# A change to a kernel

A Trainium2 kernel in Tile. Each change is traced through the code before it is run; then its result is given, and at the end why.

## The inputs

The reference program's inputs, by name, type and shape:

~~~text
L0_attn_hidden_states: float32 [16, 256, 128]
L0_attn_Wq: float32 [128, 128]
L0_attn_Wk: float32 [128, 128]
L0_attn_Wv: float32 [128, 128]
L0_attn_conv_q: float32 [128, 4]
L0_attn_conv_k: float32 [128, 4]
L0_attn_conv_v: float32 [128, 4]
L0_attn_Wb: float32 [4, 128]
L0_attn_Wmix: float32 [4, 128]
L0_attn_norm_w: float32 [32]
L0_attn_Wo: float32 [128, 128]
L0_ffn_Wq: float32 [128, 128]
L0_ffn_bq: float32 [128]
L0_ffn_Wk: float32 [128, 128]
L0_ffn_bk: float32 [128]
L0_ffn_Wv: float32 [128, 128]
L0_ffn_bv: float32 [128]
L0_ffn_Wo: float32 [128, 128]
L0_ffn_bo: float32 [128]
L0_ffn_gW: float32 [128, 8]
L0_ffn_gb: float32 [8]
L0_ffn_W1: float32 [8, 128, 256]
L0_ffn_b1: float32 [8, 256]
L0_ffn_W2: float32 [8, 256, 128]
L0_ffn_b2: float32 [8, 128]
L0_ffn_ln1_g: float32 [128]
L0_ffn_ln1_b: float32 [128]
L0_ffn_ln2_g: float32 [128]
L0_ffn_ln2_b: float32 [128]
L1_attn_w_in: float32 [128, 512]
L1_attn_conv_w: float32 [256, 1, 4]
L1_attn_conv_b: float32 [256]
L1_attn_w_B: float32 [256, 16]
L1_attn_w_C: float32 [16, 256]
L1_attn_w_out: float32 [256, 128]
L1_ffn_Wg: float32 [8, 128]
L1_ffn_W1: float32 [8, 256, 128]
L1_ffn_W2: float32 [8, 128, 256]
L1_ffn_W3: float32 [8, 256, 128]
L2_attn_w1: float32 [128, 128]
L2_attn_w2: float32 [128, 128]
L2_attn_v: float32 [128, 1]
L2_ffn_centroids: float32 [8, 128]
L2_ffn_ln_g: float32 [128]
L2_ffn_ln_b: float32 [128]
L2_ffn_w1: float32 [8, 128, 512]
L2_ffn_b1: float32 [8, 512]
L2_ffn_w2: float32 [8, 512, 128]
L2_ffn_b2: float32 [8, 128]
L3_attn_pos_embed: float32 [4, 256, 128]
L3_attn_W_Q: float32 [16, 128, 64]
L3_attn_b_Q: float32 [16, 64]
L3_attn_W_K: float32 [16, 128, 64]
L3_attn_b_K: float32 [16, 64]
L3_attn_W_V: float32 [16, 128, 64]
L3_attn_b_V: float32 [16, 64]
L3_attn_W_O: float32 [16, 64, 128]
L3_attn_b_O: float32 [128]
L3_ffn_gate_w: float32 [6, 128]
L3_ffn_gate_b: float32 [6]
L3_ffn_ew1: float32 [6, 128, 128]
L3_ffn_ew2: float32 [6, 128, 128]
L3_ffn_ew3: float32 [6, 128, 128]
L3_ffn_fc1: float32 [128, 128]
L3_ffn_fc2: float32 [128, 128]
L3_ffn_fc3: float32 [128, 128]
~~~

## The kernel

This version passes the check below. Parts that the changes do not touch are left out, as marked.

~~~python
from contextlib import ExitStack, contextmanager
import numpy as np
import concourse.bass as bass
import concourse.tile as tile
from concourse import mybir
from concourse.ap import dram_disjoint_views
FP = mybir.dt.float32
FR = mybir.dt.float32r
HP = mybir.dt.float16
I32 = mybir.dt.int32
AF = mybir.ActivationFunctionType
ALU = mybir.AluOpType
AX = mybir.AxisListType
PSUM = bass.MemoryType.PSUM
P = 128
# ... lines 16 to 124 left out
def rsqrt(K, pool, x, n, eps, scale=1.0, tag="rs"):
# ... lines 126 to 138 left out
def load(K, pool, name, shape=None, eng=None, tag=None):
# ... lines 140 to 147 left out
def load_split(K, pool, name, scale=WS, cols=None):
# ... lines 149 to 159 left out
def split(K, pool, t, name, scale=WS, out=None):
    nc = K.nc
    hi, lo = out or tuple(pool.tile(list(t.shape), HP, name=name + n) for n in ("_hi", "_lo"))
    nc.scalar.activation(hi, t, AF.Copy, scale=scale)
    nc.vector.scalar_tensor_tensor(lo, t, scale, hi, ALU.mult, ALU.subtract)
    return hi, lo
def cut(w, s):
    return w[0][:, s], w[1][:, s]
def mm3(K, out, l, r, start=True, stop=True, place=False):
# ... lines 169 to 174 left out
    for m in i if place else ():
        in_place(K, m)
def bank(K, lane=None):
    K.turn += 1
    if lane is None:
        lane = K.lane[K.turn % len(K.lane)]
    return K.ps.tile([P, 512], FP, name=f"ps{lane}", bufs=K.banks[lane])
@contextmanager
def lane(K, *lanes):
    old, K.lane = K.lane, lanes
    yield
    K.lane = old
def lanes(K, es, *n):
    K.ps = es.enter_context(K.tc.tile_pool(name=f"psum{K.turn}", bufs=1, space=PSUM))
    K.banks, K.lane = n, (0, 1)
# ... lines 190 to 194 left out
        st = pool.tile([P, 6], FP, name=tag + "st")
# ... lines 196 to 212 left out
def x_normal(K, out, x, ln, blk, n=0, eng=None):
# ... lines 214 to 220 left out
def ln_rows(K, wk, x, g, b, tag, eng=None):
# ... lines 222 to 227 left out
def transposed_parts(K, pool, x, tag, bufs=None, place=False):
# ... lines 229 to 231 left out
    for j in range(n):
        i = nc.tensor.transpose(ps[:, 128 * j : 128 * j + 128], x[:, j, :], K.ident)
        if place:
            in_place(K, i)
# ... lines 236 to 248 left out
class Dispatch:
    def __init__(self, K, es, E, name):
        nc = K.nc
        self.K, self.E = K, E
        p = es.enter_context(K.tc.tile_pool(name=name, bufs=1))
        self.wk = es.enter_context(K.tc.tile_pool(name=name + "w", bufs=2))
# ... lines 255 to 268 left out
    def scatter(self, rows, idx):
        self.K.nc.gpsimd.indirect_dma_start(
            out=self.views[self.nv], out_offset=bass.IndirectOffsetOnAxis(ap=idx, axis=0), in_=rows, in_offset=None
        )
        self.nv += 1
    def choose(self, L, sel):
        K, wk = self.K, self.wk
# ... lines 276 to 282 left out
        for s in range(2):
            nc.vector.tensor_tensor(eq, L, bc(m8[:, :, s : s + 1]), ALU.is_equal)
            if s:
                nc.vector.tensor_tensor(eq, eq, sel[:, 0], ALU.subtract)
            nc.vector.tensor_tensor(eq, eq, K.iota.unsqueeze(1).to_broadcast([P, 4, 8]), ALU.mult)
            nc.vector.tensor_reduce(ix.rearrange("p n a -> p (n a)"), eq, AX.X, ALU.max)
            nc.vector.tensor_tensor(sel[:, s], eq, bc(ix), ALU.is_equal)
        return m8
    def place(self, blk, sel, rows):
        K, wk, E = self.K, self.wk, self.E
        nc = K.nc
        both = wk.tile([P, 4, E], HP, name="both")
        nc.vector.tensor_tensor(both, sel[:, 0, :, 0:E], sel[:, 1, :, 0:E], ALU.add)
# ... lines 296 to 310 left out
        nc.vector.tensor_tensor(
            pf, sel[:, :, :, 0:E], self.eix.unsqueeze(1).unsqueeze(1).to_broadcast([P, 2, 4, E]), ALU.mult
        )
        nc.vector.tensor_reduce(self.ex[:, :, js], pf, AX.X, ALU.add)
        nc.vector.tensor_tensor(pf, sel[:, :, :, 0:E], base[:, 0:4].unsqueeze(1).to_broadcast([P, 2, 4, E]), ALU.mult)
# ... lines 316 to 322 left out
        K, E = self.K, self.E
# ... lines 324 to 373 left out
    def tile(self, wk, t):
        nc = self.K.nc
        r = nc.sync.value_load(self.tab[0:1, 0, t : t + 1], min_val=0, max_val=self.E * CAP)
        x = wk.tile([P, 2, D], FP, name="mt_x", bufs=3)
        nc.sync.dma_start(x, rows_of(self.XD[bass.ds(r, 256), :]))
        return x
# ... lines 380 to 385 left out
        K = self.K
# ... lines 387 to 401 left out
class Delta:
    CS = 4096.0
    def __init__(self, K, es):
        nc, tc = K.nc, K.tc
        self.K = K
# ... lines 407 to 409 left out
        with tc.tile_pool(name="l0tap", bufs=2) as tp:
            w = load(K, tp, "l0_wqkv")
            for k, (hi, lo) in enumerate(self.taps):
# ... lines 413 to 415 left out
                nc.scalar.activation(hi, c, AF.Copy)
                nc.vector.tensor_tensor(lo, c, hi, ALU.subtract)
        self.wk = es.enter_context(tc.tile_pool(name="l0wk", bufs=1))
# ... lines 419 to 439 left out
    def prepare(self, half, xn, G):
        K, wk = self.K, self.wk
# ... lines 442 to 448 left out
        for i in range(3):
# ... lines 450 to 460 left out
            yield
# ... lines 462 to 470 left out
        yield
# ... lines 472 to 481 left out
        yield
# ... lines 483 to 486 left out
        yield
        for b in range(2):
# ... lines 489 to 499 left out
            yield
# ... lines 501 to 506 left out
            yield
# ... lines 508 to 512 left out
            yield
    def solve(self, G):
        K, wk = self.K, self.wk
# ... lines 516 to 518 left out
        for j in range(1, 31):
# ... lines 520 to 525 left out
            if j % 2 == 0:
                yield
        nc.vector.transpose(G.AT, A)
    def product(self, blocks, eng, rhs):
        K = self.K
# ... lines 531 to 536 left out
    def finish1(self, G, F):
        K, wk = self.K, self.wk
# ... lines 539 to 548 left out
        yield
    def finish2(self, G, F):
        K, wk = self.K, self.wk
# ... lines 552 to 561 left out
        yield
    def finish3(self, G, F):
        K, wk = self.K, self.wk
# ... lines 565 to 574 left out
        yield
# ... lines 576 to 578 left out
        for n in range(1, 7):
# ... lines 580 to 582 left out
            yield
# ... lines 584 to 587 left out
        yield
    def finish5(self, G, F):
        K, wk = self.K, self.wk
# ... lines 591 to 596 left out
        yield
# ... lines 598 to 605 left out
        yield
    def finish6(self, G, F):
        K, wk = self.K, self.wk
# ... lines 609 to 616 left out
        yield
    def begin(self, G, XNT):
        K, wk = self.K, self.wk
# ... lines 620 to 622 left out
        for half in range(2):
# ... lines 624 to 626 left out
            in_place(K, i)
            yield from self.prepare(half, xn, G)
        yield from self.solve(G)
    def finish(self, G):
# ... lines 631 to 634 left out
        for t in range(4 + len(stages) - 1):
            for i in reversed(range(len(stages))):
                if 0 <= t - i < 4:
                    yield from stages[i](G, F[t - i])
    def run(self, XNT):
        G = [Ctx() for _ in range(4)]
        for g in range(4):
            G[g].g = g
            yield from self.begin(G[g], XNT)
            if g:
                yield from self.finish(G[g - 1])
        yield from self.finish(G[3])
def in_place(K, i):
    if K.mark:
        K.tc.add_manual_dep(i.ins, K.mark, K.after, reason="keeps its place beside other work")
class Beside:
    def __init__(self, K, pieces, lane):
        self.K, self.pieces, self.lane, self.n, self.done = K, pieces, lane, 0, False
    def until(self, n):
        while self.n < n and not self.done:
            with lane(self.K, self.lane):
                self.done = next(self.pieces, self) is self
            self.n += 1
class Attn0:
    def __init__(self, K, es, vec):
        nc = K.nc
        self.K = K
        self.vec = vec
        wp = es.enter_context(K.tc.tile_pool(name="l0fw", bufs=1))
        self.wk = es.enter_context(K.tc.tile_pool(name="l0f", bufs=2))
# ... lines 665 to 701 left out
        K, wk = self.K, self.wk
# ... lines 703 to 714 left out
        K = self.K
        C.q = self.wk.tile([P, 4, 512], HP, name="stk")
# ... lines 717 to 719 left out
        K = self.K
# ... lines 721 to 734 left out
        K, wk = self.K, self.wk
# ... lines 736 to 806 left out
    def out(self, b, z, xr):
        K, wk = self.K, self.wk
        nc = K.nc
        for qt in range(2):
            p2 = bank(K)
            nc.tensor.transpose(p2[:, 0:128], z[:, qt], K.ident)
            zT = wk.tile([P, 128], FP, name="zT")
            nc.scalar.activation(zT, p2[:, 0:128], AF.Copy)
            nc.tensor.matmul(p2[:, 128:256], zT, self.o, start=True, stop=True)
            nc.vector.tensor_tensor(xr[:, 2 * b + qt, :], xr[:, 2 * b + qt, :], p2[:, 128:256], ALU.add)
    def run(self, enter, first, done, beside):
        K, wk = self.K, self.wk
# ... lines 819 to 821 left out
        for blk in range(NB):
            C = Ctx()
# ... lines 824 to 841 left out
        for t, _, f, on in sorted(plan, key=lambda e: e[:2]):
            beside(t)
            with lane(K, on):
                f()
    def gates(self, blk, dsp, x1, keep):
        K, wk = self.K, self.wk
# ... lines 848 to 858 left out
        sel = wk.tile([P, 2, 4, 8], FP, name="sel")
        m8 = dsp.choose(L, sel)
# ... lines 861 to 868 left out
        nc.vector.tensor_tensor(ew, sel, E.unsqueeze(1).to_broadcast([P, 2, 4, 8]), ALU.mult)
# ... lines 870 to 873 left out
        dsp.place(blk, sel, x1)
# ... lines 875 to 885 left out
def l0_experts(K, es, dsp, dr):
    nc = K.nc
    wp = es.enter_context(K.tc.tile_pool(name="l0e", bufs=1))
    wk = es.enter_context(K.tc.tile_pool(name="l0ew", bufs=2))
# ... lines 890 to 895 left out
    def enter(t):
        dr.until(n + 4 * t)
# ... lines 898 to 926 left out
def layer0(K, stages):
    nc, tc = K.nc, K.tc
    xd = K.ap["x"]
    XNT = K.nc.dram_tensor("xnt0_d", [NB, P, 1024], HP, kind="Internal").ap()
# ... lines 931 to 933 left out
    with ExitStack() as es:
        lanes(K, es, 3, 2, 0, 1, 1, 1)
        st = es.enter_context(tc.tile_pool(name="l0st", bufs=1))
# ... lines 937 to 943 left out
        with lane(K, 0):
            with ExitStack() as ea:
# ... lines 946 to 967 left out
                at.run(enter, first, done, lambda t: dr.until((t - 10) * 0.9))
            with ExitStack() as ee, lane(K, 0, 1):
# ... lines 970 to 972 left out
        with lane(K, 0):
            for blk in range(NB):
                rows = K.X[:, 4 * blk : 4 * blk + 4, :]
                nc.sync.dma_start(rows, blk_rows(KD, blk))
                dr.until(dr.n + 12)
# ... lines 978 to 980 left out
        dr.until(10000)
# ... lines 982 to 1003 left out
def onehot_slots(K, wk, lo, hi, name="oh"):
# ... lines 1005 to 1007 left out
    nc.vector.tensor_scalar(a, K.slot16, lo, None, ALU.is_ge)
    nc.vector.tensor_scalar(b, K.slot16, hi, None, ALU.is_ge)
    nc.vector.tensor_tensor(a, a, b, ALU.subtract)
    return a
def l1_route(K, st, wk, XNT, mx):
# ... lines 1013 to 1035 left out
    vi = V.bitcast(I32)
    nc.vector.tensor_scalar(key, vi, 31, -(1 << 31), ALU.arith_shift_right, ALU.bitwise_or)
    nc.vector.tensor_tensor(key, key, vi, ALU.bitwise_xor)
    part = st.tile([P, 2, 256], I32, name="part1")
    nc.vector.tensor_scalar(part[:, 0], key, 14, None, ALU.logical_shift_right)
    nc.vector.tensor_scalar(part[:, 1], key, 0x3FFF, None, ALU.bitwise_and)
    kf = st.tile([P, 2, 256], FP, name="keyf")
    nc.vector.tensor_copy(kf[:, 0], part[:, 0])
    nc.vector.tensor_copy(kf[:, 1], part[:, 1])
    def search(v, first, rounds, tag):
        base = st.tile([P, 1], FP, name=tag)
        nc.vector.memset(base, first)
        for r in reversed(range(rounds)):
            d = dig[:, 7 * r : 7 * r + 7]
            ta = wk.tile([P, 3], FP, name="ta")
            nc.vector.scalar_tensor_tensor(ta, base.to_broadcast([P, 3]), -1.0, d[:, 4:7], ALU.mult, ALU.add)
            tv = wk.tile([P, 4], FP, name="tv")
            nc.vector.tensor_scalar(tv, d[:, 0:4], base, None, ALU.add)
            ca = wk.tile([P, 3], FP, name="ca")
            cv = wk.tile([P, 4], FP, name="cv")
            for i in range(3):
                nc.scalar.activation(junk[:, 0], v, AF.Sign, bias=ta[:, i : i + 1], accum_out=ca[:, i : i + 1])
            for i in range(4):
                nc.vector.tensor_scalar(junk[:, 1], v, tv[:, i : i + 1], None, ALU.is_ge, ALU.add, accum_out=cv[:, i : i + 1])
            ps = bank(K)
            nc.tensor.matmul(ps[:, 4:7], K.ones32, c16, start=True, stop=False)
            nc.tensor.matmul(ps[:, 4:7], half, ca, start=False, stop=True)
            K.mark = nc.tensor.matmul(ps[:, 0:4], same, cv, start=True, stop=True).ins.name
            mx.until(mx.n + 1)
            c7 = wk.tile([P, 7], FP, name="c7")
            dg = wk.tile([P, 1], FP, name="dg")
            nc.vector.tensor_scalar(c7, ps[:, 0:7], 511.5, None, ALU.is_ge, ALU.add, accum_out=dg)
            nc.vector.scalar_tensor_tensor(base, dg, 8.0**r, base, ALU.mult, ALU.add)
        return base
    hi = search(kf[:, 0], 0.0, 6, "kh")
    v = st.tile([P, 256], FP, name="keyv")
    nc.vector.tensor_scalar(v, kf[:, 0], hi, None, ALU.is_equal)
    nc.vector.scalar_tensor_tensor(v, kf[:, 1], 1.0, v, ALU.add, ALU.mult)
    nc.vector.tensor_scalar(kf[:, 0], kf[:, 0], hi, 70000.0, ALU.is_gt, ALU.mult)
    nc.vector.tensor_tensor(v, v, kf[:, 0], ALU.add)
    lo = search(v, 1.0, 5, "kl")
    both = st.tile([P, 2], I32, name="khl")
    nc.vector.tensor_copy(both[:, 0:1], hi)
    nc.vector.tensor_scalar(lo, lo, -1.0, None, ALU.add)
    nc.vector.tensor_copy(both[:, 1:2], lo)
    nc.vector.scalar_tensor_tensor(both[:, 0:1], both[:, 0:1], 14, both[:, 1:2], ALU.logical_shift_left, ALU.bitwise_or)
    thr = to_threshold(K, wk, both[:, 0:1], 1)
    c1 = wk.tile([P, 1], FP, name="cnt")
    nc.vector.tensor_scalar(junk[:, 1], V, thr, None, ALU.is_gt, ALU.add, accum_out=c1)
    ps = bank(K)
    nc.tensor.matmul(ps[:, 0:1], same, c1, start=True, stop=True)
    above = ps[:, 0:1]
    tn = st.tile([P, 3], FP, name="tn")
    nc.vector.tensor_copy(tn[:, 0:1], thr)
    nc.vector.tensor_scalar(tn[:, 1:2], above, -1.0, 512.0, ALU.mult, ALU.add)
    nc.vector.tensor_reduce(tn[:, 2:3], V, AX.X, ALU.max)
    ps = bank(K)
    for i in range(3):
        nc.tensor.transpose(ps[:, 128 * i : 128 * i + 128], tn[:, i : i + 1].to_broadcast([P, P]), K.ident)
    R = st.tile([P, 2, E], FP, name="thrp")
    nc.vector.tensor_copy(R, ps[:, 0:256].rearrange("p (i q) -> p i q", q=128)[:, :, 0:E])
    M = st.tile([P, E], FP, name="maxp")
    nc.vector.tensor_reduce(M, ps[:, 256:384].rearrange("p (w e) -> p e w", e=E), AX.X, ALU.max)
    bc = lambda t: t.unsqueeze(2).to_broadcast([P, E, 32])
    eq = st.tile([P, E, 32], FP, name="eq")
    nc.vector.tensor_tensor(eq, S, bc(R[:, 0]), ALU.is_equal)
    sel = st.tile([P, E, 32], FP, name="sel1")
    nc.vector.tensor_tensor(sel, S, bc(R[:, 0]), ALU.is_gt)
    C, _, _ = prefix(K, st, wk, eq, E, "pe")
    nc.vector.tensor_tensor(C, C, bc(R[:, 1]), ALU.is_le)
    nc.vector.tensor_tensor(C, C, eq, ALU.mult)
    nc.vector.tensor_tensor(sel, sel, C, ALU.add)
    C, lo, hi = prefix(K, st, wk, sel, E, "ps")
    idx = st.tile([P, E, 4], I32, name="idx1")
    slots(K, st, wk, C, lo, hi, E, idx, "s1")
    return idx, M
# ... lines 1112 to 1120 stand in the diff
    nc.tensor.matmul(ps[:, 0:E], K.utri, t16, start=True, stop=True)
    lo = st.tile([P, E], FP, name=tag + "lo")
    nc.vector.tensor_copy(lo, ps[:, 0:E])
    nc.vector.tensor_tensor(C, C, lo.unsqueeze(2).to_broadcast([P, E, 32]), ALU.add)
    hi = st.tile([P, E], FP, name=tag + "hi")
    nc.vector.tensor_copy(hi, C[:, :, 31])
    return C, lo, hi
def slots(K, st, wk, C, lo, hi, E, idx, tag):
    nc = K.nc
    R = st.tile([P, E, 33], HP, name=tag + "R")
    nc.vector.tensor_copy(R[:, :, 0:32], C)
    nc.vector.tensor_copy(R[:, :, 32:33], K.pix.unsqueeze(1).to_broadcast([P, E, 1]))
    for e0 in range(0, E, 2):
        ps = bank(K)
        ne = min(2, E - e0)
        es = slice(e0, e0 + ne)
        for e in range(e0, e0 + ne):
            oh = onehot_slots(K, wk, lo[:, e : e + 1], hi[:, e : e + 1])
            for t in range(4):
                c = ((e - e0) * 4 + t) * 33
                nc.tensor.matmul(ps[:, c : c + 33], oh[:, 128 * t : 128 * t + 128], R[:, e], start=True, stop=True)
        cw = ps[:, 0 : 132 * ne].rearrange("p (e t w) -> p e t w", e=ne, t=4)
        le = st.tile([P, ne, 4, 32], FP, name=tag + "le")
        nc.vector.tensor_tensor(le, cw[:, :, :, 0:32], K.slotp.unsqueeze(1).unsqueeze(3).to_broadcast([P, ne, 4, 32]), ALU.is_le)
        n = st.tile([P, ne, 4], FP, name=tag + "n")
        nc.vector.tensor_reduce(n, le, AX.X, ALU.add)
        nc.vector.scalar_tensor_tensor(idx[:, es], cw[:, :, :, 32], 32.0, n, ALU.mult, ALU.add)
def l1_mixer(K, wp, wk, XNT, S):
    nc = K.nc
    wz = load_split(K, wp, "l1_win", cols=slice(256, 512))
    cw = load_row(K, wp, "l1_conv", 1280).rearrange("p (k c) -> p k c", k=5)
    w = wk.tile([P, 256], FP, name="winx", bufs=1)
    nc.sync.dma_start(w, K.ap["l1_win"][:, 0:256])
    tap = []
    for k in range(4):
        t = wk.tile([P, 256], FP, name="wtap")
        nc.gpsimd.tensor_tensor(t, w, cw[:, k], ALU.mult)
        tap.append(split(K, wp, t, f"tap{k}"))
    cb = wp.tile([P, 256], HP, name="cb")
    nc.gpsimd.memset(cb, 0.0)
    nc.gpsimd.tensor_scalar(cb[0:1], cw[0:1, 4], WS, None, ALU.mult)
    nc.gpsimd.tensor_scalar(cb[32:33], cw[32:33, 4], WS, None, ALU.mult)
    t = wk.tile([P, 256], FP, name="wtap")
    nc.gpsimd.tensor_scalar(t[32:33], cw[32:33, 4], WS, None, ALU.mult)
    nc.gpsimd.tensor_tensor(cb[32:33], t[32:33], cb[32:33], ALU.subtract)
    one = wp.tile([P, 512], HP, name="one1")
    nc.gpsimd.memset(one, 1.0)
    wb = load(K, wp, "l1_wb")
    nc.gpsimd.tensor_scalar(wb, wb, 0.05 / WS, None, ALU.mult)
    wc = load(K, wp, "l1_wc")
    wout = load(K, wp, "l1_wout")
    nc.gpsimd.tensor_scalar(wout, wout, 0.5 / WS, None, ALU.mult)
    decay = wp.tile([P, 512], FP, name="decay")
    nc.gpsimd.memset(decay, 0.9)
    for b in range(2):
        nc.gpsimd.memset(decay[:, 256 * b : 256 * b + 1], 0.0)
    yield
    H = []
    for half in range(2):
        xcs = []
        for c in range(4):
            blk = 2 * c + half
            xc = wk.tile([P, 2, 512], FP, name="xc", bufs=4)
            for ch in range(2):
                ps = bank(K)
                cs = slice(128 * ch, 128 * ch + 128)
                in_place(K, nc.tensor.matmul(ps, cb[:, cs], one, start=True, stop=False))
                pv = ps.rearrange("p (b t) -> p b t", b=2)
                for k in (3, 2, 1, 0):
                    xv = XNT[:, :, 512 * blk : 512 * blk + 512].rearrange("p a (b t) -> p a b t", b=2)[:, :, :, : 253 + k]
                    mm3(K, pv[:, :, 3 - k :], cut(tap[k], cs), (xv[:, 0], xv[:, 1]), start=False, stop=(k == 0))
                th = wk.tile([P, 512], FP, name="thm")
                nc.scalar.activation(th, ps, AF.Tanh, scale=0.5 / WS)
                yield
                in_place(K, nc.vector.scalar_tensor_tensor(xc[:, ch], th, 1.0, ps, ALU.add, ALU.mult))
            xcs.append(xc)
# ... lines 1197 to 1205 left out
    for blk in range(NB):
        c, half = blk // 2, blk % 2
        yz = wk.tile([P, 2, 512], FP, name="yz")
        for ch in range(2):
            zp, yp = bank(K), bank(K)
            in_place(K, nc.tensor.matmul(yp, wc[:, 256 * c + 128 * ch : 256 * c + 128 * ch + 128], H[half], start=True, stop=True))
# ... lines 1212 to 1214 left out
            yield
            in_place(K, nc.vector.scalar_tensor_tensor(th, th, 1.0, zp, ALU.add, ALU.mult))
# ... lines 1217 to 1225 left out
    yield
def l1_experts(K, wp, wk, idx, M, XND, YD, mx):
# ... lines 1228 to 1234 left out
    for e in range(8):
        G = wk.tile([P, 4, D], FP, name="G", bufs=3)
        for t in range(4):
            nc.gpsimd.indirect_dma_start(out=G[:, t, :], out_offset=None, in_=XND, in_offset=bass.IndirectOffsetOnAxis(ap=idx[:, e, t : t + 1], axis=0))
# ... lines 1239 to 1251 left out
        for f in range(2):
            h1, h3 = bank(K), bank(K)
            c = 512 * e + 128 * f
            mm3(K, h1, cut(w13, slice(c, c + 128)), parts(xt))
            mm3(K, h3, cut(w13, slice(c + 256, c + 384)), parts(xt))
            th = wk.tile([P, 512], FP, name="th1")
            K.mark = nc.scalar.activation(th, h1, AF.Tanh, scale=0.5 / WS).ins.name
            nc.vector.scalar_tensor_tensor(th, th, 1.0, h1, ALU.add, ALU.mult)
            nc.vector.tensor_tensor(hT[:, f], th, h3, ALU.mult)
            mx.until(mx.n + 1)
        yp = bank(K)
        y = wk.tile([P, 4, D], FP, name="y1")
        new = []
        for t in range(4):
            s = slice(128 * t, 128 * t + 128)
            for f in range(2):
                nc.tensor.matmul(yp[:, s], hT[:, f, s], w2[:, (2 * e + f) * D : (2 * e + f + 1) * D], start=(f == 0), stop=(f == 1))
            nc.vector.tensor_scalar(y[:, t], yp[:, s], ex[:, t : t + 1], None, ALU.mult)
            i = nc.gpsimd.indirect_dma_start(
                out=YD[t], out_offset=bass.IndirectOffsetOnAxis(ap=idx[:, e, t : t + 1], axis=0), in_=y[:, t, :], in_offset=None, compute_op=ALU.add
            )
            for o in last:
                K.tc.add_manual_dep(i.ins, o, K.after, reason="adds to the same rows in turn")
            new.append(i.ins.name)
        last = new
def layer1(K, stages):
    nc, tc = K.nc, K.tc
    XND = nc.dram_tensor("xn1_d", [NT, D], FP, kind="Internal").ap()
    YB = nc.dram_tensor("y1_d", [NT, D], FP, kind="Internal").ap()
    with ExitStack() as es:
        lanes(K, es, 2, 3, 3)
        st = es.enter_context(tc.tile_pool(name="l1st", bufs=1))
        wk = es.enter_context(tc.tile_pool(name="l1wk", bufs=2))
        z = st.tile([P, 512], FP, name="zero1")
        nc.gpsimd.memset(z, 0.0)
        for b in range(NB):
            nc.sync.dma_start(rows_of(YB[512 * b : 512 * b + 512, :]), z.rearrange("p (j d) -> p j d", d=D))
        YD = dram_disjoint_views(YB, 4)
        XNT = st.tile([P, 2, NT], HP, name="XNT1")
        S = nc.dram_tensor("s1_d", [NT, D], FP, kind="Internal").ap()
        for blk in range(NB):
            xb = K.X[:, 4 * blk : 4 * blk + 4, :]
            if blk % 4 == 0:
                ln = x_stats(K, wk, blk)
            xn = wk.tile([P, 4, D], FP, name="xn1")
            x_normal(K, xn, xb, ln, blk, 1)
            nc.sync.dma_start(rows_of(XND[512 * blk : 512 * blk + 512, :]), xn)
            ps = bank(K)
            for j in range(4):
                nc.tensor.transpose(ps[:, 128 * j : 128 * j + 128], xn[:, j, :], K.ident)
            s = slice(512 * blk, 512 * blk + 512)
            nc.scalar.activation(XNT[:, 0, s], ps, AF.Copy)
            nc.vector.tensor_tensor(XNT[:, 1, s], ps, XNT[:, 0, s], ALU.subtract)
        mx = Beside(K, l1_mixer(K, st, wk, XNT, S), 1)
        mx.done = "g1" in stages
        mx.until(6)
        if "s1" not in stages:
            with lane(K, 0):
                idx, M = l1_route(K, st, wk, XNT, mx)
            with lane(K, 0, 2):
                l1_experts(K, st, wk, idx, M, XND, YD, mx)
        mx.until(1000)
        K.mark = None
        for blk in range(NB):
            rows = K.X[:, 4 * blk : 4 * blk + 4, :]
            sb = wk.tile([P, 4, D], FP, name="sb1")
            if "g1" not in stages:
                nc.sync.dma_start(sb, rows_of(S[512 * blk : 512 * blk + 512, :]))
            if "s1" in stages:
                nc.vector.tensor_copy(rows, sb)
                continue
            g = wk.tile([P, 4, D], FP, name="g1", bufs=3)
            nc.sync.dma_start(g, rows_of(YB[512 * blk : 512 * blk + 512, :]))
            silu_half(K, wk, g, g)
            if "g1" in stages:
                nc.vector.tensor_copy(rows, g)
                continue
            nc.vector.tensor_tensor(g, g, sb, ALU.mult)
            nc.gpsimd.tensor_tensor(rows, rows, g, ALU.add)
# ... lines 1331 to 1337 stand in the diff
        si = S.bitcast(I32)
        key = st.tile([P, 8, 32], I32, name="key2")
        nc.vector.tensor_scalar(key, si, 31, -(1 << 31), ALU.arith_shift_right, ALU.bitwise_or)
        nc.vector.tensor_tensor(key, key, si, ALU.bitwise_xor)
        h = st.tile([P, 8, 32], I32, name="half2")
        self.hi = st.tile([P, 8, 32], FP, name="hi2")
        self.lo = st.tile([P, 8, 32], FP, name="lo2")
        nc.vector.tensor_scalar(h, key, 16, None, ALU.logical_shift_right)
        nc.vector.tensor_copy(self.hi, h)
        nc.vector.tensor_scalar(key, key, 0xFFFF, None, ALU.bitwise_and)
        nc.vector.tensor_copy(self.lo, key)
    def search(self, v, first, tag, beside):
        K, wk = self.K, self.wk
        nc = K.nc
        base = wk.tile([P, 1], FP, name=tag)
        nc.vector.memset(base, first)
        for r in range(4):
            ge = wk.tile([P, 15, 32], HP, name="ge")
            nc.vector.scalar_tensor_tensor(
                ge,
                v.unsqueeze(1).to_broadcast([P, 15, 32]),
                base,
                self.dig[:, 15 * r : 15 * r + 15].unsqueeze(2).to_broadcast([P, 15, 32]),
                ALU.subtract,
                ALU.is_ge,
            )
            ps = bank(K)[:, 0:120]
            gv = ge.rearrange("p n (a b) -> p a n b", a=4)
            for a in range(4):
                i = nc.tensor.matmul(ps, K.ones16, gv[:, a], start=(a == 0), stop=(a == 3))
            K.mark = i.ins.name
            if r or tag == "bh":
                beside()
            cnt = wk.tile([P, 15], FP, name="cnt2")
            nc.vector.tensor_reduce(cnt, ps.rearrange("p (n b) -> p n b", b=8), AX.X, ALU.add)
            dg = wk.tile([P, 1], FP, name="dg2")
# ... lines 1374 to 1384 stand in the diff
        else:
            H = self.search(hi, 0.0, "bh", beside)
            v = wk.tile([P, 32], FP, name="v2")
            t = wk.tile([P, 32], FP, name="t2")
            nc.vector.tensor_scalar(t, hi, H, None, ALU.is_equal)
            nc.vector.scalar_tensor_tensor(v, lo, 1.0, t, ALU.add, ALU.mult)
            nc.vector.tensor_scalar(t, hi, H, 70000.0, ALU.is_gt, ALU.mult)
            nc.vector.tensor_tensor(v, v, t, ALU.add)
            L = self.search(v, 1.0, "bl", beside)
            eq = wk.tile([P, 32], FP, name="eq2")
            n = wk.tile([P, 2], HP, name="n2")
            C = wk.tile([P, 32], FP, name="C2")
            nf = wk.tile([P, 1], FP, name="nf2")
            nc.vector.tensor_scalar(eq, v, L, None, ALU.is_equal)
            nc.vector.tensor_scalar(s, v, L, None, ALU.is_gt, ALU.add, accum_out=nf)
            nc.vector.tensor_copy(n[:, 0:1], nf)
            nc.vector.tensor_tensor_scan(C, K.carry[:, 0:32], eq, 0.0, ALU.mult, ALU.add)
            nc.vector.tensor_copy(n[:, 1:2], C[:, 31:32])
            ps = bank(K)
            nc.tensor.matmul(ps[:, 0:1], K.ones16, n[:, 0:1], start=True, stop=False)
            K.mark = nc.tensor.matmul(ps[:, 0:1], K.utri, n[:, 1:2], start=False, stop=True).ins.name
            beside()
            q = wk.tile([P, 1], FP, name="q2")
            nc.vector.tensor_copy(q, ps[:, 0:1])
            nc.vector.scalar_tensor_tensor(C, C, q, self.full, ALU.add, ALU.is_le)
            nc.vector.tensor_tensor(C, C, eq, ALU.mult)
# ... lines 1411 to 1418 stand in the diff
        self.K, self.XN, self.XNT, self.S = K, XN, XNT, S
        wp = es.enter_context(K.tc.tile_pool(name="l2a", bufs=1))
        self.wk = es.enter_context(K.tc.tile_pool(name="l2aw", bufs=2))
        self.w = load_split(K, wp, "l2_w12")
        self.v = load(K, wp, "l2_v")
        self.band = load(K, wp, "band")
        self.sel = load(K, wp, "sel16")
        self.pq = []
        for i in range(2):
            p = wp.tile([P, 2, 272], FP, name=f"PT{i}")
            q = wp.tile([P, 2, 288], FP, name=f"QT{i}")
            nc.gpsimd.memset(p[:, :, 0:7], 0.0)
            nc.gpsimd.memset(p[:, :, 263:], 0.0)
            nc.gpsimd.memset(q[:, :, 0:15], 0.0)
            nc.gpsimd.memset(q[:, :, 271:], 0.0)
            self.pq.append((p, q))
    def project(self, blk, B):
        K = self.K
        B.pq = p, q = self.pq[blk % 2]
        xt = parts(self.XNT, slice(512 * blk, 512 * blk + 512))
        for i, dst in enumerate((q[:, :, 15:271], p[:, :, 7:263])):
            ps = bank(K)
            mm3(K, ps, cut(self.w, slice(128 * i, 128 * i + 128)), xt, place=True)
            K.nc.scalar.activation(dst, ps.rearrange("p (b t) -> p b t", b=2), AF.Copy, scale=1.0 / WS)
        yield
    def run(self):
        B = [Ctx() for _ in range(NB)]
        for t in range(NB + 2):
            todo = [f(t - i, B[t - i]) for i, f in ((2, self.mix), (1, self.scores), (0, self.project)) if 0 <= t - i < NB]
            while todo:
                for g in list(todo):
                    if next(g, self) is self:
                        todo.remove(g)
                    else:
                        yield
    def scores(self, blk, B):
        K, wk = self.K, self.wk
        nc = K.nc
        PT, QT = B.pq
        ss = bank(K)
        for b in range(2):
            p = PT[:, b].rearrange("p (k m) -> p m k", m=16).unsqueeze(3).to_broadcast([P, 16, 17, 16])
            q = QT[:, b]
            win = bass.AP(tensor=q.tensor, offset=q.offset, ap=[q.ap[0], [1, 16], [16, 17], [1, 16]])
            for h in range(2):
                A = wk.tile([P, 8, 17, 16], FP, name="A2", bufs=3)
                ms = slice(8 * h, 8 * h + 8)
                nc.gpsimd.tensor_tensor(A, p[:, ms], win[:, ms], ALU.add)
                nc.scalar.activation(A, A, AF.Tanh)
                Af = A.rearrange("p m k i -> p m (k i)")
                for i in range(2):
                    for c in range(4):
                        m = 8 * h + 2 * c + i
                        o = nc.tensor.matmul(
                            ss[32 * c : 32 * c + 32, 256 * b : 256 * b + 256],
                            self.v[:, 2 * h + i],
                            Af[:, m - 8 * h, 15 - m : 271 - m],
                            start=(h == 0 and i == 0),
                            stop=(h == 1 and i == 1),
                            tile_position=(0, 32 * c),
                        )
                        in_place(K, o)
                yield
        B.sc = wk.tile([P, 512], FP, name="sc2")
        nc.scalar.activation(B.sc, ss, AF.Copy)
    def mix(self, blk, B):
        K, wk = self.K, self.wk
        nc = K.nc
        sc = B.sc
        ps = bank(K)
        for j in range(4):
            in_place(K, nc.tensor.transpose(ps[:, 128 * j : 128 * j + 128], sc[:, 128 * j : 128 * j + 128], K.ident))
        sv = ps.rearrange("p (j c r) -> p j c r", j=4, c=4)[:, :, :, 0:4]
        mx = wk.tile([P, 4], FP, name="mx2")
        nc.vector.tensor_reduce(mx, sv, AX.XY, ALU.max)
        E = wk.tile([P, 4, 4, 4], FP, name="E2")
        nc.vector.tensor_tensor(E, sv, mx.unsqueeze(2).unsqueeze(3).to_broadcast([P, 4, 4, 4]), ALU.subtract)
# ... lines 1496 to 1499 left out
        yield
        ps = bank(K)
        for j in range(4):
            in_place(K, nc.tensor.transpose(ps[0:16, 128 * j : 128 * j + 128], E[:, j].rearrange("p c r -> p (c r)"), K.ident))
        wT = wk.tile([16, 512], FP, name="wT2")
        nc.scalar.activation(wT, ps[0:16, :], AF.Copy)
        yield
        ws = bank(K)
        in_place(K, nc.tensor.matmul(ws, self.sel, wT, start=True, stop=True))
        op = bank(K)
        for b in range(2):
# ... lines 1511 to 1514 left out
            for t in range(2):
                j = 2 * b + t
                for i in range(2):
# ... lines 1518 to 1520 left out
                    in_place(K, o)
            yield
# ... lines 1523 to 1525 left out
class Experts2:
    def __init__(self, K, es, ND, gb, gW):
        nc = K.nc
        self.K, self.ND = K, ND
        wp = es.enter_context(K.tc.tile_pool(name="l2e", bufs=1))
        self.wk = es.enter_context(K.tc.tile_pool(name="l2ew", bufs=2))
# ... lines 1532 to 1537 left out
        self.YD = nc.dram_tensor("y2_d", [NT, D], FP, kind="Internal").ap()
        self.views = dram_disjoint_views(self.YD, 32)
    def weights(self):
        K = self.K
        for c in range(8):
            s = slice(512 * c, 512 * c + 512)
            t = K.wtmp.tile([P, 512], FP, name="wtmp")
            in_place(K, K.nc.sync.dma_start(t, K.ap["l2_w1"][:, s]))
# ... lines 1546 to 1551 left out
            yield
    def run(self, e, idx):
        K, wk = self.K, self.wk
        nc = K.nc
        G = wk.tile([P, 4, D], FP, name="G2")
        for t in range(4):
            nc.gpsimd.indirect_dma_start(out=G[:, t, :], out_offset=None, in_=self.ND, in_offset=bass.IndirectOffsetOnAxis(ap=idx[:, 0, t : t + 1], axis=0))
        xt = transposed_parts(K, wk, G, "xgt2", place=True)
        yield
        hT = [wk.tile([P, 512], FP, name="hT2", bufs=5) for _ in range(4)]
        for f in range(4):
# ... lines 1563 to 1566 left out
            nc.scalar.activation(hT[f], hp, AF.Gelu_apprx_tanh, bias=b1, scale=1.0 / WS)
            yield
        yp = bank(K)
        y = wk.tile([P, 4, D], FP, name="y2")
        for t in range(4):
            s = slice(128 * t, 128 * t + 128)
            for f in range(4):
                in_place(K, nc.tensor.matmul(yp[:, s], hT[f][:, s], self.w2[:, (4 * e + f) * D : (4 * e + f + 1) * D], start=(f == 0), stop=(f == 3)))
            yield
        nc.vector.scalar_tensor_tensor(
            y, yp.rearrange("p (t d) -> p t d", t=4), 0.5, self.b2[:, e * D : (e + 1) * D].unsqueeze(1).to_broadcast([P, 4, D]), ALU.mult, ALU.add
        )
        for t in range(4):
            nc.gpsimd.indirect_dma_start(
                out=self.views[4 * e + t], out_offset=bass.IndirectOffsetOnAxis(ap=idx[:, 0, t : t + 1], axis=0), in_=y[:, t, :], in_offset=None
            )
        yield
def layer2(K, stages):
    nc, tc = K.nc, K.tc
    ND = nc.dram_tensor("nrm2_d", [NT, D], FP, kind="Internal").ap()
    RD = nc.dram_tensor("r2_d", [NTL, P], FP, kind="Internal").ap()
    with ExitStack() as es:
        lanes(K, es, 2, 3, 3)
        st = es.enter_context(tc.tile_pool(name="l2st", bufs=1))
        wk = es.enter_context(tc.tile_pool(name="l2wk", bufs=2))
        XN = st.tile([P, NTL, D], FP, name="XN2")
        XNT = st.tile([P, 2, NT], HP, name="XNT2")
        S = nc.dram_tensor("s2_d", [NT, D], FP, kind="Internal").ap()
        gb = load(K, st, "l2_gb")
        gW = st.tile([P, 1], FP, name="gW2")
        nc.gpsimd.tensor_scalar(gW, gb[:, 0:1], WS, None, ALU.mult)
        K.lane = 0, 2
        R2 = st.tile([P, NTL], FP, name="R2")
        for blk in range(NB):
            js = slice(4 * blk, 4 * blk + 4)
            xb = K.X[:, js, :]
            if blk % 4 == 0:
                r, m, mv = x_stats(K, wk, blk)
                v = wk.tile([P, 16], FP, name="lxw")
                nc.vector.tensor_tensor(v, mv[:, :, 1], r, ALU.mult)
                nc.vector.tensor_tensor(v, v, r, ALU.mult)
                r2 = rsqrt(K, wk, v, 16, 1e-5, tag="ly")
                nc.vector.tensor_copy(R2[:, 4 * blk : 4 * blk + 16], r2)
                rr, mm = (wk.tile([P, 16], FP, name="lx" + n) for n in "ab")
                nc.vector.tensor_tensor(rr, r, r2, ALU.mult)
                nc.vector.tensor_tensor(mm, m, r2, ALU.mult)
            xn = XN[:, js, :]
            x_normal(K, xn, xb, (r, m), blk, 1)
            nm = wk.tile([P, 4, D], FP, name="nm2")
            x_normal(K, nm, xb, (rr, mm), blk, 4, nc.gpsimd)
            nc.sync.dma_start(rows_of(ND[512 * blk : 512 * blk + 512, :]), nm)
            ps = bank(K)
            for j in range(4):
                nc.tensor.transpose(ps[:, 128 * j : 128 * j + 128], xn[:, j, :], K.ident)
            s = slice(512 * blk, 512 * blk + 512)
            nc.scalar.activation(XNT[:, 0, s], ps, AF.Copy)
            nc.vector.tensor_tensor(XNT[:, 1, s], ps, XNT[:, 0, s], ALU.subtract)
        ps = bank(K)[0:NTL, 0:P]
        nc.tensor.transpose(ps, R2, K.ident)
        rT = st.tile([NTL, P], FP, name="R2T")
        nc.scalar.activation(rT, ps, AF.Copy)
        nc.sync.dma_start(RD, rT)
        rw = st.tile([P, 32], FP, name="R2W")
        nc.sync.dma_start(rw, RD.rearrange("j (a w) -> (j a) w", w=32))
        cf = load(K, st, "l2_cen")
        cen = split(K, st, cf, "cen2", gW)
        ps = bank(K)
        nc.tensor.matmul(ps[:, 256:264], gb[:, 1:2].to_broadcast([P, P]), cf, start=True, stop=True)
        cb = st.tile([P, 8], FP, name="cenb")
        nc.scalar.activation(cb, ps[:, 256:264], AF.Copy, scale=WS)
        for w in range(32):
            mm3(K, ps[:, 8 * w : 8 * w + 8], (XNT[:, 0, w::32], XNT[:, 1, w::32]), cen)
        S8 = st.tile([P, 8, 32], FP, name="s82")
        nc.vector.tensor_tensor(S8, ps[:, 0:256].rearrange("p (w e) -> p e w", e=8), rw.unsqueeze(1).to_broadcast([P, 8, 32]), ALU.mult)
        nc.vector.tensor_tensor(S8, S8, cb.unsqueeze(2).to_broadcast([P, 8, 32]), ALU.add)
        at = Local(K, es, XN, XNT, S)
# ... lines 1643 to 1649 stand in the diff
                bal = Balanced(K, st, wk, S8)
                idx = [st.tile([P, 1, 4], I32, name=f"idx2_{e}") for e in range(8)]
# ... lines 1652 to 1657 stand in the diff
                C.n, C.e = 0, 0
# ... lines 1659 to 1667 stand in the diff
        K.mark = None
        for blk in range(NB):
            js = slice(4 * blk, 4 * blk + 4)
            rows = K.X[:, js, :]
            sb = wk.tile([P, 4, D], FP, name="sb2")
            if "g2" not in stages:
                nc.sync.dma_start(sb, rows_of(S[512 * blk : 512 * blk + 512, :]))
            if "s2" in stages:
                nc.vector.tensor_copy(rows, sb)
                continue
            g = wk.tile([P, 4, D], FP, name="g2")
            nc.sync.dma_start(g, rows_of(ex.YD[512 * blk : 512 * blk + 512, :]))
            nc.vector.scalar_tensor_tensor(g, XN[:, js], 0.5, g, ALU.mult, ALU.add)
            silu_half(K, wk, g, g)
            if "g2" in stages:
                nc.vector.tensor_copy(rows, g)
                continue
            nc.vector.tensor_tensor(g, g, sb, ALU.mult)
            nc.gpsimd.tensor_tensor(rows, rows, g, ALU.add)
class Heads:
    def __init__(self, K, es, SD):
        nc = K.nc
        self.K, self.SD = K, SD
        wp = es.enter_context(K.tc.tile_pool(name="l3a", bufs=1))
        self.wk = es.enter_context(K.tc.tile_pool(name="l3aw", bufs=2))
        self.wq, self.wk_, self.wv = (load_split(K, wp, "l3_w" + n) for n in "qkv")
        self.b = load(K, wp, "l3_bqk")
        nc.gpsimd.tensor_scalar(self.b, self.b, WS, None, ALU.mult)
        bv = load(K, wp, "l3_bv")
        self.wo = load(K, wp, "l3_wo")
        bo = load_row(K, wp, "l3_bo", D)
        ps = bank(K)
        for c in range(8):
            nc.tensor.matmul(ps[:, 0:D], bv[:, c : c + 1].to_broadcast([P, P]), self.wo[:, c * D : (c + 1) * D], start=(c == 0), stop=(c == 7))
        self.bo = wp.tile([P, D], FP, name="l3_bo_t")
        nc.vector.tensor_tensor(self.bo, ps[:, 0:D], bo, ALU.add)
        up = load(K, wp, "up")
        self.up = wp.tile([P, P], HP, name="up16")
        nc.gpsimd.tensor_copy(self.up, up)
        self.big = wp.tile([P, P], HP, name="big16")
        nc.gpsimd.tensor_scalar(self.big, K.ident, 60000.0, None, ALU.mult)
        sp = load(K, wp, "spread")
        self.spread = wp.tile([P, 2, P], HP, name="spread16")
        nc.gpsimd.tensor_copy(self.spread.rearrange("p i q -> p (i q)"), sp)
        self.kpad = []
        for i in range(4):
            t = wp.tile([P, 2, 2, 2, 256], HP, name=f"kp{i}")
            nc.gpsimd.memset(t, 0.0)
            self.kpad.append(t)
        self.rz = []
        for i in range(3):
            t = wp.tile([P, 2, P], FP, name=f"rz3_{i}")
            nc.gpsimd.memset(t, 0.0)
            self.rz.append(t)
        self.n = 0
    def keys(self, c, xn):
        K, wk = self.K, self.wk
        nc = K.nc
        s = slice(128 * c, 128 * c + 128)
        q, k = (wk.tile([P, 2, 512], HP, name=n + "3", bufs=4 if n == "q" else 2) for n in "qk")
        for t, w, b in ((q, self.wq, self.b[:, c : c + 1]), (k, self.wk_, self.b[:, 8 + c : 9 + c])):
            ps = bank(K)
            mm3(K, ps, cut(w, s), parts(xn))
            nc.scalar.activation(t[:, 0], ps, AF.Identity, bias=b)
            nc.vector.scalar_tensor_tensor(t[:, 1], ps, b, t[:, 0], ALU.add, ALU.subtract)
        kp = self.kpad[self.n % 4]
        self.n += 1
        for h in range(2):
            r = slice(64 * h, 64 * h + 64)
            nc.sync.dma_start(kp[r, :, h].rearrange("p a b t -> p a (b t)"), k[r])
        return q, kp
    def values(self, xn, b):
        K, wk = self.K, self.wk
        V = wk.tile([P, 2, 1024], FP, name="V3")
        for kt in range(2):
            s = slice(256 * b + 128 * kt, 256 * b + 128 * kt + 128)
            for i in range(2):
                ps = bank(K)
# ... lines 1746 to 1749 left out
        K, wk = self.K, self.wk
# ... lines 1751 to 1772 left out
        K, wk = self.K, self.wk
# ... lines 1774 to 1787 left out
        K, wk = self.K, self.wk
# ... lines 1789 to 1819 left out
        K, wk = self.K, self.wk
# ... lines 1821 to 1829 left out
        K = self.K
# ... lines 1831 to 1861 left out
class Experts3:
    def __init__(self, K, es, dsp, ZD):
        nc = K.nc
        self.K, self.dsp, self.ZD = K, dsp, ZD
        wp = es.enter_context(K.tc.tile_pool(name="l3e", bufs=1))
        self.wk = es.enter_context(K.tc.tile_pool(name="l3ew", bufs=2))
# ... lines 1868 to 1875 left out
    def gates(self, blk, rows, xn):
        K, wk, dsp = self.K, self.wk, self.dsp
# ... lines 1878 to 1891 left out
        sel = wk.tile([P, 2, 4, 8], FP, name="sel3")
        m8 = dsp.choose(L, sel)
# ... lines 1894 to 1898 left out
        dsp.place(blk, sel, rows)
    def shared(self, blk, xn):
        K, wk = self.K, self.wk
# ... lines 1902 to 1914 left out
        K, wk, dsp = self.K, self.wk, self.dsp
# ... lines 1916 to 1933 left out
def layer3(K, stages):
    nc, tc = K.nc, K.tc
    SD = nc.dram_tensor("s3_d", [NT, D], FP, kind="Internal").ap()
    with ExitStack() as es:
        lanes(K, es, 2, 6)
        st = es.enter_context(tc.tile_pool(name="l3st", bufs=1))
        wk = es.enter_context(tc.tile_pool(name="l3wk", bufs=2))
        XNT = st.tile([P, NB, 2, 512], HP, name="XNT3")
# ... lines 1942 to 1945 left out
        with lane(K, 0):
# ... lines 1947 to 1961 left out
        if "g3" not in stages:
            with lane(K, 1):
# ... lines 1964 to 1983 left out
    K = Ctx()
    K.tc, K.nc, K.ap = tc, nc, ap
    with ExitStack() as es:
        cst = es.enter_context(tc.tile_pool(name="cst", bufs=1))
        K.turn = 0
        K.mark = None
        K.after = mybir.DependencyInfo(mybir.DependencyClass.Sync, mybir.DependencyReason.DATA)
        K.wtmp = es.enter_context(tc.tile_pool(name="wtmp", bufs=2))
        def open_x():
            K.X = es.enter_context(tc.tile_pool(name="xp", bufs=1, side="right")).tile([P, NTL, D], FP, name="X")
        K.open_x = open_x
        K.ident = load(K, cst, "ident")
        K.iota = load(K, cst, "iota")
        K.mtix = load(K, cst, "mtix")
        u = load(K, cst, "utri")
        K.utri = cst.tile([P, P], HP, name="utri16")
        nc.gpsimd.tensor_copy(K.utri, u)
        K.ones16 = cst.tile([P, P], HP, name="ones16")
        nc.gpsimd.memset(K.ones16, 1.0)
        K.ones32 = cst.tile([P, P], FP, name="ones32")
        nc.gpsimd.memset(K.ones32, 1.0)
        K.slot16 = cst.tile([P, 512], HP, name="slot16")
# ... lines 2006 to 2008 left out
        K.slotp = load(K, cst, "slotp")
        K.pix = load(K, cst, "pix")
        K.carry = cst.tile([P, 256], FP, name="carry")
# ... lines 2012 to 2026 left out
def kernel(**inputs):
    import concourse.bacc as bacc
    from concourse.bass_utils import run_bass_kernel_spmd
# ... lines 2030 to 2037 left out
~~~

## The check

Each version is built for the chip and then run in the instruction-level simulator with its race detector on. The run must end, and the outputs must be finite and agree with the reference within bounds. A version can fail by a data race, a semaphore race, a deadlock, NaN or inf, wrong values, a read of memory that it has not written, or a refusal by the build. The simulator fills memory that was never written with NaN and refuses most reads of bytes that still belong to an earlier tile. Tile gives a tile its slot at its first write; tiles of one tag take their slots in the order in which the code first writes them, while other ready work may be reordered; a deadlock over slots is found when the kernel is built.

## Change 1, to the kernel above

~~~diff
--- before.py
+++ after.py
@@ -1112,9 +1112,10 @@
 def prefix(K, st, wk, x, E, tag):
     nc = K.nc
     C = st.tile([P, E, 32], FP, name=tag + "C")
-    nc.vector.tensor_tensor_scan(
+    i = nc.vector.tensor_tensor_scan(
         C.rearrange("p e w -> p (e w)"), K.carry[:, 0 : 32 * E], x.rearrange("p e w -> p (e w)"), 0.0, ALU.mult, ALU.add
     )
+    in_place(K, i)
     t16 = wk.tile([P, E], HP, name=tag + "t")
     nc.vector.tensor_copy(t16, C[:, :, 31])
     ps = bank(K)
@@ -1331,7 +1332,7 @@
 class Balanced:
     def __init__(self, K, st, wk, S):
         nc = K.nc
-        self.K, self.st, self.wk = K, st, wk
+        self.K, self.st, self.wk, self.sel = K, st, wk, {}
         self.dig = load_row(K, st, "dig4", 60)
         self.full = st.tile([P, 32], FP, name="c512")
         nc.gpsimd.memset(self.full, 512.0)
@@ -1374,11 +1375,11 @@
             nc.vector.tensor_scalar(cnt, cnt, 511.5, None, ALU.is_ge, ALU.add, accum_out=dg)
             nc.vector.scalar_tensor_tensor(base, dg, 16.0 ** (3 - r), base, ALU.mult, ALU.add)
         return base
-    def take(self, e, idx, beside):
+    def take(self, e, beside):
         K, wk = self.K, self.wk
         nc = K.nc
         hi, lo = self.hi[:, e], self.lo[:, e]
-        sel = wk.tile([P, 1, 32], FP, name="sel2")
+        self.sel[e] = sel = self.st.tile([P, 1, 32], FP, name=f"sel2_{e}")
         s = sel[:, 0]
         if e == 7:
             nc.vector.tensor_scalar(s, hi, 0.0, None, ALU.is_ge)
@@ -1411,8 +1412,14 @@
             nc.vector.tensor_tensor(s, s, C, ALU.add)
             rest = self.hi[:, e + 1 :]
             nc.vector.scalar_tensor_tensor(rest, sel.to_broadcast([P, 7 - e, 32]), -1e6, rest, ALU.mult, ALU.add)
-        C, lo, hi = prefix(K, wk, wk, sel, 1, "p2")
-        slots(K, wk, wk, C, lo, hi, 1, idx, "s2")
+    def index(self, e, idx):
+        K, wk = self.K, self.wk
+        with lane(K, 0):
+            C, lo, hi = prefix(K, wk, wk, self.sel[e], 1, "p2")
+        yield
+        with lane(K, 0):
+            slots(K, wk, wk, C, lo, hi, 1, idx, "s2")
+        yield
 class Local:
     def __init__(self, K, es, XN, XNT, S):
         nc = K.nc
@@ -1643,7 +1650,7 @@
         ex = Experts2(K, es, ND, gb, gW)
         da = Beside(K, at.run(), 1)
         da.done = "g2" in stages
-        PRE, RA, RX = 4, 1.1, 1.2
+        PRE, RA, RX = 4, 1.1, 1.6
         da.until(PRE)
         if "s2" not in stages:
             with lane(K, 0):
@@ -1652,6 +1659,7 @@
                 def run():
                     yield from ex.weights()
                     for e in range(8):
+                        yield from bal.index(e, idx[e])
                         yield from ex.run(e, idx[e])
                 dx = Beside(K, run(), 2)
                 C = Ctx()
@@ -1659,9 +1667,9 @@
                 def beside():
                     C.n += 1
                     da.until(PRE + RA * C.n)
-                    dx.until(min(8 + 10 * C.e, RX * C.n))
+                    dx.until(min(8 + 12 * C.e, RX * C.n))
                 for e in range(8):
-                    bal.take(e, idx[e], beside)
+                    bal.take(e, beside)
                     C.e = e + 1
                 dx.until(100)
         da.until(1000)
~~~

### Trace

1. The hunks, in order.
 - `prefix`: the scan instruction is named `i` and passed to `in_place`. It writes tile `tag + "C"`.
 - `Balanced.__init__`: adds an empty dict `self.sel`.
 - `take`: drops `idx`; `sel` moves from `wk` tag `sel2` (2 buffers) to `st`, names `sel2_0` to `sel2_7`, shape [128,1,32] FP.
 - End of `take`: `prefix` and `slots` move into generator `index(e, idx)`, with two yields, each part under `lane(K, 0)`.
 - `layer2`: `RX` 1.2 becomes 1.6.
 - `run()`: `yield from bal.index(e, idx[e])` before `ex.run`.
 - `beside`: the cap `8 + 10 * C.e` becomes `8 + 12 * C.e`; the call becomes `bal.take(e, beside)`. The line `dx.until(100)` is unchanged.

2. The `in_place` in `prefix`. Is the mark earlier than the scan? `K.mark` holds the name of an instruction already traced: in `l1_route` the last `search` matmul into `ps[:, 0:4]`, in layer 2 a matmul of `search` or of `take`. The edge goes from an older TensorE instruction to a newer VectorE one, so it forms no cycle by itself. In layer 1 the scan reads `eq` or `sel`, which depend on the search's counts anyway. This closes.

3. The new `sel` tiles. Eight names of 32 floats are 128 bytes each, 1 KiB per partition in `st` at most, against two slots released from `wk`; growth is small. Who writes `sel2_e` before `prefix` reads it? For e < 7, `nc.vector.tensor_scalar(s, v, L, None, ALU.is_gt, ...)` and then `tensor_tensor(s, s, C, ALU.add)`; for e == 7, `tensor_scalar(s, hi, 0.0, None, ALU.is_ge)`. All fill the 32 columns. The read in `index` is through the same tile, so Tile adds the semaphore.

4. Can `index(e)` run before `take(e)` has filled `self.sel[e]`? The steps of `dx` must be counted. `weights` yields once in each trip of `for c in range(8)`: 8. `index` yields twice. `Experts2.run` yields once after `transposed_parts`, once per `f` (4), once per `t` (4) and once after the scatters: 10. So an expert takes 12, and the first resume of `index(e)` is number 8 + 12e + 1.
 - While `take(0)` runs, `C.e` = 0 and the cap is 8: only weights.
 - While `take(1)` runs, the cap is 20: expert 0 complete, `index(1)` (resume 21) not started.
 - While `take(6)` runs, the cap is 80: experts 0 to 5.
 The dict is therefore always filled in time, and the cap of 12 agrees with the two new yields.

5. PSUM lane 0 has 2 banks in layer 2 (`lanes(K, es, 2, 3, 3)`). In `search`, `ps` is written, then `beside()` runs, then `tensor_reduce` reads `ps`. Inside that call `index` may take a second and a third `ps0`. Does the third wait for ever? The second is released by the `nc.vector.tensor_copy(lo, ps[:, 0:E])`, which does not need the search's bank. The first is released by the `cnt` reduce, which needs only the search's matmuls; it stands later in the code but needs nothing from `slots`. Neither release depends on the third tile, so no cycle shows. Two engines on one bank are serialized by Tile's tracking of the tile.

6. `lane(K, 0)` inside `Beside`'s lane 2: no yield lies within the inner `with`, so `K.lane` returns to (2,) before each suspension. The tags `p2C`, `p2lo` and `p2hi` live across one yield, with a single `index` in flight. `idx[e]` is written by `slots` and read by the gather of `ex.run` afterwards in the same generator. This closes too.

7. The end of the schedule. `take(7)` makes no `beside` call in the printed branch; it has no search. The calls before it: each of experts 0 to 6 makes 4 in `"bh"`, 3 in `"bl"` (`if r or tag == "bh"`) and 1 after `q`'s matmul, so 8; 7 × 8 = 56 and 1.6 × 56 = 89.6, but the cap during `take(6)` is 80. So `dx.n` is at most 80 when the loop ends. Then `dx.until(100)` runs `while self.n < n and not self.done` up to n = 100.

8. How many are needed? 8 + 8 × 12 = 104 yields. The old total was 8 + 8 × 10 = 88, below 100. Resumes 81 to 92 serve expert 6. For expert 7: resume 93 is the prefix, 94 the slots, 95 the gather and transposes, 96 to 99 the four `f` trips, 100 the matmuls of `t` = 0. Resumes 101 to 103 (t = 1, 2, 3) and 104 (the `scalar_tensor_tensor` into `y` and the four scatters) never happen. Is there another call that drains `dx`? The hunk runs on to `da.until(1000)`, which drives `at.run()` only, and the next printed line is `K.mark = None`. None is left.

9. What the missing scatters leave. `take` sets each chosen token's `rest` down by 1e6 so that later experts do not take it, and expert 7 takes what remains: with 512 slots each, 8 × 512 = 4096 rows, each row of `y2_d` written by one expert. Expert 7's 512 rows of `self.YD`, an `Internal` DRAM tensor, have no other writer in the printed lines; lines 1532 to 1537 are left out, but a zero fill would not suit a tensor that every row of which is scattered once. Then `nc.sync.dma_start(g, rows_of(ex.YD[...]))` loads them, `scalar_tensor_tensor(g, XN, 0.5, g, mult, add)` and `silu_half` carry them, and `tensor_tensor(rows, rows, g, ALU.add)` puts them into `K.X`.

10. Weighing. The lane 0 sharing and the order of `sel` close. The step count does not: on every schedule, 100 of 104 steps are traced and the last expert's rows stay unwritten. The simulator fills such memory with NaN, so NaN is expected at the load of those rows into `g`. Naming the cause a read of unwritten memory is the near alternative, and finite wrong values would follow only if an unseen line filled the buffer. The forecast is NaN.

Verdict before the run: it produces NaN or inf (chance of passing: 3 in 100).

### Result

The version produced NaN or inf.

~~~text
NonfiniteError: y2_d has 8832 nan elements, 13.4765625%
~~~

## Trying a fix

Steps 8 and 9 found it: 100 of 104 resumes leave expert 7 unscattered. The message's 8832 elements are 69 rows of 128, and 13.4765625% makes the checked read 65536 elements, one 512-row block of `y2_d`. The final `dx.until(100)` must exhaust the generator; the other final drains have ample bounds.

~~~diff
--- before.py
+++ after.py
@@ -1672,5 +1672,5 @@
                     bal.take(e, beside)
                     C.e = e + 1
-                dx.until(100)
+                dx.until(1000)
         da.until(1000)
         K.mark = None
~~~

`until` stops at `done`, so a bound of 1000 runs all 104 yields and the end of the generator, and all 32 scatters are traced. The four added pieces need only lane 2 banks and tiles that earlier experts already used in the same order, and `sel2_7` stays in `st`. A race in `index` would have been hidden by the NaN only where it shows later in the run; a build refusal is unlikely. Chance of passing: 94 in 100.

The patched version passed the check.

The pass confirms that the final bound was the fault and that the last pieces of expert 7 bring no slot cycle in the build and no race in the simulator; the patched version was not run on a chip. The patch cures the fault: it adds no ordering edge, gives up no overlap and keeps every part of the change. The other final drains, `da.until(1000)`, `mx.until(1000)` and `dr.until(10000)`, were left as they stood.

## Why change 1 failed

An instruction of a generator exists only if a resume reaches it. `Beside.until(n)` stops at whichever comes first, `n` or `done`, and leaves the rest untraced without an error. The final call on `dx` therefore has to end on `done`. Before the change its total of 88 lay below the bound, so the literal `100` acted as "to the end"; the two yields of `index`, taken eight times, used up that margin.

Tile can order only what is traced, so no semaphore or dependency could have supplied the missing scatters. The code shows that a chip would also get no scatter and would use whatever DRAM held (not run).

The trace in hindsight. The forecast was right. Step 8 decided it, and its count holds, as do the caps of step 4 and the 56 calls of step 7. The exact total of 104 takes it that the left-out lines 1546 to 1551 and 1563 to 1566 hold no `yield`; the patch does not depend on that. Step 9 rested in part on left-out lines when it doubted a zero fill of `self.YD`; the NaN in `y2_d` settles that. The message stops at `y2_d`, at the checked read that loads `g`, so in this run the NaN did not go on through `g` into `K.X`. The patched version keeps the lane 0 sharing of step 5 and the `sel` order of step 4, so those points hold in the build and the simulator.

To carry over. When yields are added to a generator that is driven by resume counts, recount its total and compare it with every limit that drives it, above all the final draining call.
